# A change to a kernel

A Trainium2 kernel in Tile for eight cores. Each change is traced through the code before it is run; then its result is given, and at the end why.

## The inputs

From the reference program:

~~~python
kernel_name = 'mk_vit_tower_postln_d1_tok_img256_r4_409163'
~~~

The reference program's inputs, by name, type and shape, before any split over the cores:

~~~text
x: bfloat16 [8, 64, 128, 64]
L0_tok_W: bfloat16 [64, 1152]
L0_ffn_router_w: bfloat16 [8, 64]
L0_ffn_w1: bfloat16 [8, 64, 64]
L0_ffn_b1: bfloat16 [8, 64]
L0_ffn_w2: bfloat16 [8, 64, 64]
L0_ffn_b2: bfloat16 [8, 64]
~~~

## The kernel

This version passes the check below.

~~~python
import math
import numpy as np
import concourse.bass as bass
from concourse import mybir
F32 = mybir.dt.float32
BF = mybir.dt.bfloat16
AF = mybir.ActivationFunctionType
OP = mybir.AluOpType
AX = mybir.AxisListType
ALL = [list(range(8))]
C = 64
NT = 8
E = 8
OW = 65
VW = 66
NORM_FLOOR = 1e-24
LN_EPS = 1e-5
LN_SHIFT = 24
SYM = (1, 2, 3)
def input_shard_spec():
    return {"x": (("core_a", "core_b", "hbm"), None, None, None)}
def bc(ap, n):
    k = len(ap.shape)
    return ap.unsqueeze(k).to_broadcast([*ap.shape, n])
def dft_rows():
    import ml_dtypes
    p, f = np.arange(16), np.arange(9)
    ang = 2 * np.pi * np.outer(f, p) / 16
    d = np.concatenate([np.cos(ang), -np.sin(ang)]) / 4.0
    hi = d.astype(ml_dtypes.bfloat16)
    lo = (d - hi.astype(np.float64)).astype(ml_dtypes.bfloat16)
    rows = np.zeros((4, 32, 2, 16), ml_dtypes.bfloat16)
    rows[:, :18, 0], rows[:, :18, 1] = hi, lo
    return rows.reshape(128, 32)
def kernel(tc, ins, outs):
    nc = tc.nc
    x, W = ins["x"], ins["L0_tok_W"]
    rw, w1, b1, w2, b2 = (ins["L0_ffn_" + k] for k in ("router_w", "w1", "b1", "w2", "b2"))
    out = outs[0]
    dft = nc.inline_tensor(dft_rows(), name="dft_rows")
    pid = nc.partition_id()
    pool_pid = nc.gpsimd.partition_id()
    with (
        tc.tile_pool(name="const", bufs=1) as cp,
        tc.tile_pool(name="work", bufs=1) as wp,
        tc.tile_pool(name="e", bufs=6) as ep,
        tc.tile_pool(name="pss", bufs=2, space=bass.MemoryType.PSUM) as pss,
        tc.tile_pool(name="pso", bufs=1, space=bass.MemoryType.PSUM) as pso,
    ):
        nc.scalar.preload_act_table_set("natural_log_exp_and_others")
        wr = cp.tile([128, 16, C], BF, name="wr")
        wv = W[:, :].rearrange("(g d) (r c) -> g r d c", g=4, c=C)
        dsb = cp.tile([128, 2, 16], BF, name="dsb")
        nc.gpsimd.dma_start(out=dsb[:].rearrange("p a b -> p (a b)"), in_=dft[:, :])
        for g in range(4):
            (nc.sync if g % 2 == 0 else nc.scalar).dma_start(out=wr[32 * g : 32 * g + 18], in_=wv[g])
        xt = wp.tile([128, 72, C], BF, name="xt")
        for a, b in ((0, 24), (24, 48), (48, 72)):
            bb = min(b, 64)
            nc.sync.dma_start(out=xt[0:64, a:b, :], in_=x[0, :, a:b, :])
            nc.scalar.dma_start(out=xt[64:128, a:bb, :], in_=x[0, :, 64 + a : 64 + bb, :])
        w1d = cp.tile([128, E, C], BF, name="w1d")
        w1v = w1[:, :, :].rearrange("e d h -> d e h")
        w2p = cp.tile([128, 4, C], BF, name="w2p")
        b2s = cp.tile([8, C], BF, name="b2s")
        b1r = cp.tile([4, 128], BF, name="b1r")
        rwr = cp.tile([8, 2, C], BF, name="rwr")
        warm = cp.tile([128, 512], BF, name="warm")
        nc.vector.memset(warm[:], 0.0)
        eps = cp.tile([128, 1], F32, name="eps")
        nc.vector.memset(eps[:], LN_EPS * 2.0**LN_SHIFT)
        shift = cp.tile([128, 1], F32, name="shift")
        nc.vector.memset(shift[:], 0.5 * LN_SHIFT * math.log(2.0))
        vm = wp.tile([128, NT, VW], BF, name="vm")
        nc.vector.memset(vm[:, :, C : C + 1], 5.0)
        idt = cp.tile([128, 128], BF, name="idt")
        nc.gpsimd.memset(idt[:], 0.0)
        nc.gpsimd.affine_select(
            out=idt[:], in_=idt[:], compare_op=OP.not_equal, fill=1.0, base=0, pattern=[[-1, 128]], channel_multiplier=1
        )
        send = [wp.tile([128, 8, 4 * OW], BF, name=f"send{b}") for b in range(2)]
        for b in range(2):
            nc.gpsimd.memset(send[b][:], 0.0)
        nc.gpsimd.dma_start(out=w1d[0:64], in_=w1v)
        nc.gpsimd.dma_start(out=w1d[64:128], in_=w1v)
        nc.gpsimd.dma_start(out=w2p[:], in_=w2[:, :, :].rearrange("(k e) h d -> (e h) k d", e=2))
        nc.gpsimd.dma_start(out=b2s[:], in_=b2[:, :])
        nc.gpsimd.dma_start(out=b1r[:], in_=b1[:, :].rearrange("(k e) h -> k (e h)", e=2))
        nc.gpsimd.dma_start(out=rwr[:, 0, :], in_=rw[:, :])
        nc.gpsimd.dma_start(out=rwr[:, 1, :], in_=rw[:, :])
        res2 = cp.tile([128, C], BF, name="res2")
        nc.gpsimd.tensor_add(out=res2[:], in0=idt[:, 0:64], in1=idt[:, 64:128])
        nc.gpsimd.tensor_scalar(out=res2[:], in0=res2[:], scalar1=2.0, scalar2=1.0, op0=OP.mult, op1=OP.mult)
        sel = cp.tile([8, E, C], BF, name="sel")
        nc.gpsimd.tensor_copy(sel[:], bc(idt[0:8, 0:8], C))
        def rsqrt(dst, src, bias=0.0):
            nc.scalar.activation(dst, src, AF.Ln, scale=float(2**LN_SHIFT), bias=bias)
            nc.scalar.activation(dst, dst, AF.Exp, scale=-0.5, bias=shift[:])
        h = wp.tile([128, NT, C], F32, name="h")
        f = wp.tile([128, NT, C], F32, name="f")
        ss = wp.tile([128, NT], F32, name="ss")
        rn = wp.tile([128, NT], F32, name="rn")
        mx = wp.tile([128, NT], F32, name="mx")
        negm = wp.tile([128, NT], F32, name="negm")
        em = wp.tile([128, NT], F32, name="em")
        sq = wp.tile([128, NT, C], F32, name="sq")
        vp = wp.tile([128, NT, OW], BF, name="vp")
        ftd = wp.tile([128, NT, 128], BF, name="ftd")
        mine = wp.tile([128, 4, 128], BF, name="mine")
        def ks(ap, hf):
            return ap.rearrange("p (a k) d -> p a k d", a=2)[:, :, 2 * hf : 2 * hf + 2]
        def ks2(ap, hf):
            return ap.rearrange("p (a k) -> p a k", a=2)[:, :, 2 * hf : 2 * hf + 2]
        def keep_warm(n, tag="ro"):
            wps = pso.tile([128, 512], F32, name="wps", tag=tag)
            for _ in range(n):
                nc.tensor.matmul(wps[:], lhsT=warm[:, 0:128], rhs=warm[:], start=True, stop=True)
        weff = cp.tile([128, 16, C], BF, name="weff")
        xq = wp.tile([128, 8, 9, C], BF, name="xq")
        def fold():
            psw = [pss.tile([128, 2, 512], F32, name="psw", tag="s") for _ in range(2)]
            for d in range(16):
                for part in range(2):
                    for g in range(4):
                        rows = slice(32 * g, 32 * g + 18)
                        nc.tensor.matmul(
                            psw[g // 2][0:64, g % 2, d * 16 : d * 16 + 16],
                            lhsT=wr[rows, d, :],
                            rhs=dsb[rows, part, :],
                            start=(part == 0),
                            stop=(part == 1),
                        )
            for g2 in range(2):
                src = psw[g2][0:64, :, 0:256].rearrange("c g (d p) -> c p g d", p=16)
                for hf in range(2):
                    dst = weff[64 * hf : 64 * hf + 64, :, 32 * g2 : 32 * g2 + 32].rearrange(
                        "c p (g d) -> c p g d", g=2
                    )
                    if hf == 0 and g2 == 0:
                        nc.vector.tensor_copy(dst, src)
                    else:
                        nc.scalar.copy(dst, src)
        def regroup(m0, m1):
            if m1 == 9:
                nc.vector.tensor_copy(xt[64:128, 64:72, :], xt[64:128, 63:64, :].to_broadcast([64, 8, C]))
            nc.vector.tensor_copy(
                xq[:, :, m0:m1, :], xt[:, 8 * m0 : 8 * m1, :].rearrange("c (m q) v -> c q m v", q=8)
            )
        def embed(hf):
            psh = pss.tile([128, 2, 8, C], F32, name="psh", tag="s")
            for kk in range(2):
                for p in range(16):
                    for th in range(2):
                        rows = slice(th * 64, th * 64 + 64)
                        m0 = 2 * (2 * hf + kk) + p // 8
                        nc.tensor.matmul(
                            psh[:, th, kk, :],
                            lhsT=xq[rows, p % 8, m0 : m0 + 2, :].rearrange("c m v -> c (m v)"),
                            rhs=weff[rows, p, :],
                            start=(p == 0),
                            stop=(p == 15),
                        )
            return psh[:, :, 0:2, :]
        def square(hf, hp):
            nc.scalar.activation(ks(sq[:], hf), hp, AF.Square)
            nc.vector.reduce_sum(out=ks2(ss[:], hf), in_=ks(sq[:], hf), axis=AX.X)
            nc.vector.tensor_scalar_max(ks2(ss[:], hf), ks2(ss[:], hf), NORM_FLOOR)
            rsqrt(ks2(rn[:], hf), ks2(ss[:], hf))
        def normalize(hf, hp):
            nc.vector.tensor_mul(ks(vm[:, :, 0:C], hf), hp, bc(ks2(rn[:], hf), C))
            nc.scalar.copy(ks(h[:], hf), hp)
        def flip(hf):
            pst = pso.tile([128, 2, 2, 128], BF, name="pst", tag=("t", "y0")[hf])
            for th in range(2):
                for k in range(2):
                    for u in range(2):
                        nc.tensor.transpose(
                            pst[64 * u : 64 * u + 64, th, k, :], vm[:, 4 * th + 2 * hf + k, 0:C], idt[:]
                        )
            nc.vector.tensor_copy(
                ftd[:].rearrange("p (a k) d -> p a k d", a=2)[:, :, 2 * hf : 2 * hf + 2], pst[:]
            )
        fall = wp.tile([128, 8, 512], BF, name="fall")
        vall = wp.tile([128, 8, NT * VW], BF, name="vall")
        frel = [wp.tile([128, 4, 128], BF, name=f"frel{d}") for d in SYM]
        fswap = [wp.tile([128, 4, 128], BF, name=f"fswap{d}") for d in SYM]
        f4 = wp.tile([128, NT, 128], BF, name="f4")
        v4 = wp.tile([128, NT, VW], BF, name="v4")
        def pull(d, eng, me):
            slot = bass.ds((me + d) % 8, 1)
            eng.dma_start(
                out=frel[d - 1][:].rearrange("p q t -> p (q t)"), in_=fall[:, slot, :].rearrange("p r f -> p (r f)")
            )
        def pull_swapped(d):
            slot = bass.ds((pid + d) % 8, 1)
            for up in range(2):
                nc.sync.dma_start(
                    out=fswap[d - 1][64 * up : 64 * up + 64].rearrange("p q t -> p (q t)"),
                    in_=fall[64 - 64 * up : 128 - 64 * up, slot, :].rearrange("p r f -> p (r f)"),
                )
        negm4 = wp.tile([128, NT], F32, name="negm4")
        em4 = wp.tile([128, NT], F32, name="em4")
        vp4 = wp.tile([128, NT, OW], BF, name="vp4")
        oacc = wp.tile([128, NT, OW], F32, name="oacc")
        ysave = [wp.tile([128, 4, OW], F32, name=f"ysave{d}") for d in SYM]
        units, state = [], {}
        def unit(d, *blocks):
            units.append((d, blocks))
            return len(units) - 1
        own = [unit(0, (t, 0), (t, 1)) for t in range(NT)]
        wide = {d: [unit(d, (t, 0), (t, 1)) for t in range(4)] for d in SYM}
        tall = {(d, c): [unit(d, (t, c), (t + 1, c)) for t in (4, 6)] for d in SYM for c in range(2)}
        four = [[unit(4, (t, c), (t + 1, c)) for t in (0, 2, 4, 6)] for c in range(2)]
        def qk(n):
            d, blocks = units[n]
            sc = pss.tile([128, 1024], F32, name="sc", tag="s")
            for u, (t, c) in enumerate(blocks):
                rows = slice(64 * u, 64 * u + 64)
                if d in (0, 4):
                    mov = ftd[rows, 4 * c : 4 * c + 4, :]
                else:
                    mov = (frel if u == c else fswap)[d - 1][rows]
                nc.tensor.matmul(
                    sc[:, 512 * u : 512 * u + 512],
                    lhsT=(f4 if d == 4 else ftd)[rows, t, :],
                    rhs=mov.rearrange("p q t -> p (q t)"),
                    start=True,
                    stop=True,
                )
            e = ep.tile([128, NT, 128], BF, name="e")
            ef = e[:].rearrange("p c t -> p (c t)")
            bias = negm4 if d == 4 else negm
            if blocks[0][0] == blocks[1][0]:
                t = blocks[0][0]
                nc.scalar.activation(ef, sc[:], AF.Exp, bias=bias[:, t : t + 1])
            else:
                for u, (t, c) in enumerate(blocks):
                    cols = slice(512 * u, 512 * u + 512)
                    nc.scalar.activation(ef[:, cols], sc[:, cols], AF.Exp, bias=bias[:, t : t + 1])
            state[n] = [e, None]
        def sums(c, total):
            return [pso.tile([128, 4, OW], F32, name=f"y{c}", tag=f"y{c}"), 0, total]
        def columns(n, acc):
            d, blocks = units[n]
            e = state[n][0]
            for u, (t, c) in enumerate(blocks):
                y = acc[c]
                for o in range(4):
                    nc.tensor.matmul(
                        y[0][:, o, :],
                        lhsT=e[:, 4 * u + o, :],
                        rhs=(vp4 if d == 4 else vp)[:, t, :],
                        start=(y[1] == 0),
                        stop=(y[1] >= y[2] - 4),
                        skip_group_check=True,
                    )
                    y[1] += 1
        def turn(n):
            e = state[n][0]
            tp = pso.tile([128, NT, 128], BF, name="tp", tag="t")
            for c in range(NT):
                nc.tensor.transpose(tp[:, c, :], e[:, c, :], idt[:])
            et = ep.tile([128, NT, 128], BF, name="et")
            nc.vector.tensor_copy(et[:], tp[:])
            state[n][1] = et
        def rows_(n):
            d, blocks = units[n]
            et = state[n][1]
            one = blocks[0][0] == blocks[1][0]
            ro = pso.tile([128, 2, OW], F32, name="ro", tag="ro")
            for u, (t, c) in enumerate(blocks):
                for o in range(4):
                    k = 4 * c + o
                    nc.tensor.matmul(
                        ro[:, 0 if one else u, :],
                        lhsT=et[:, 4 * u + o, :],
                        rhs=vall[:, bass.ds((pid + d) % 8, 1), k * VW : k * VW + OW].rearrange("p r w -> p (r w)"),
                        start=(u == 0 and o == 0),
                        stop=(o == 3 and (u == 1 or not one)),
                        skip_group_check=True,
                    )
            for u in range(1 if one else 2):
                t = blocks[u][0]
                nc.vector.scalar_tensor_tensor(
                    out=oacc[:, t, :], in0=ro[:, u, :], scalar=em[:, t : t + 1], in1=oacc[:, t, :], op0=OP.mult, op1=OP.add
                )
        def slot(b, d):
            return send[b][:, bass.ds((pid + d) % 8, 1), :].rearrange("p r w -> p (r w)")
        def process(pair, acc, late, between=(), close=None, mid=None, early=False):
            a, b = pair
            turn(a)
            if late is not None:
                rows_(late)
            columns(a, acc)
            for n in between[:1]:
                qk(n)
            columns(b, acc)
            if mid is not None:
                mid()
            if early:
                close()
            turn(b)
            rows_(a)
            if close is not None and not early:
                close()
            for n in between[1:]:
                qk(n)
        b1t = cp.tile([128, 4], F32, name="b1t")
        rwt = cp.tile([128, 8], BF, name="rwt")
        got = [wp.tile([128, 8, 4 * OW], BF, name=f"got{b}") for b in range(2)]
        u = wp.tile([128, NT, C], F32, name="u")
        h1 = wp.tile([128, NT, C], F32, name="h1")
        hl = wp.tile([128, NT, 2, C], BF, name="hl")
        stat6 = wp.tile([128, NT, 6], F32, name="stat6")
        mv = wp.tile([128, NT, 2], F32, name="mv")
        rstd = wp.tile([128, NT], F32, name="rstd")
        ht = [wp.tile([128, 512], BF, name=f"ht{b}") for b in range(2)]
        g = [wp.tile([128, 4, 512], BF, name=f"g{b}") for b in range(2)]
        g2 = [wp.tile([128, 4, 512], BF, name=f"g2{b}") for b in range(2)]
        lg = wp.tile([128, NT, E], F32, name="lg")
        top = wp.tile([128, NT, 8], F32, name="top")
        pr = wp.tile([128, NT, E], F32, name="pr")
        den = wp.tile([128, NT, E], F32, name="den")
        keep = wp.tile([128, NT, E], F32, name="keep")
        tot = wp.tile([128, NT], F32, name="tot")
        two = wp.tile([128, NT], F32, name="two")
        comb = wp.tile([128, NT, E], BF, name="comb")
        ct = [wp.tile([8, 512], BF, name=f"ct{b}") for b in range(2)]
        cen = wp.tile([128, NT, C], F32, name="cen")
        zo = wp.tile([128, 2, 4 * C], BF, name="zo")
        full = [wp.tile([128, 8, 4 * C], BF, name=f"full{b}") for b in range(2)]
        half = [slice(0, 4), slice(4, 8)]
        def small_weights():
            pt = pso.tile([128, 1024], BF, name="pt", tag="ro")
            nc.tensor.transpose(pt[:, 0:4], b1r[:], idt[0:4, 0:4])
            nc.tensor.transpose(pt[:, 4:12], rwr[:].rearrange("e r d -> e (r d)"), idt[0:8, 0:8])
            nc.vector.tensor_copy(b1t[:], pt[:, 0:4])
            nc.vector.tensor_copy(rwt[:], pt[:, 4:12])
        def exchange(b):
            with tc.collective(replica_groups=ALL, shared_outs=[got[b][:]], sems=1) as cc:
                cc.remote_dma_broadcast_einops(
                    got[b][:], send[b][:], remote_sem=cc.sems[0], rearrange="R p S f -> S p R f"
                )
                cc.wait_inc(cc.sems[0], 16, acquire=[got[b][:]])
        def combine(b, y):
            for d in SYM:
                nc.tensor.matmul(
                    y[0][:].rearrange("p o w -> p (o w)"),
                    lhsT=idt[:],
                    rhs=got[b][:, bass.ds((pid + 8 - d) % 8, 1), :].rearrange("p r w -> p (r w)"),
                    start=False,
                    stop=(d == SYM[-1]),
                    skip_group_check=True,
                )
            nc.vector.tensor_add(out=oacc[:, half[b], :], in0=oacc[:, half[b], :], in1=y[0][:])
        def blend(b):
            s = half[b]
            nc.vector.tensor_mul(u[:, s], f[:, s], oacc[:, s, C : C + 1].to_broadcast([128, 4, C]))
            nc.vector.tensor_add(out=u[:, s], in0=u[:, s], in1=oacc[:, s, 0:C])
        def squares(b):
            for t in range(4 * b, 4 * b + 4):
                nc.scalar.activation(sq[:, t], u[:, t], AF.Square, accum_out=ss[:, t : t + 1])
        def floor(b):
            s = half[b]
            nc.vector.scalar_tensor_tensor(
                out=two[:, s], in0=oacc[:, s, C], scalar=NORM_FLOOR, in1=oacc[:, s, C], op0=OP.mult, op1=OP.mult
            )
            nc.vector.tensor_max(ss[:, s], ss[:, s], two[:, s])
        def stats(src, b):
            s = half[b]
            for t in range(4):
                nc.vector.bn_stats(out=stat6[:, 4 * b + t, :], in_=src[:, t, :])
            for t in range(4):
                nc.vector.bn_aggr(out=mv[:, 4 * b + t, :], in_=stat6[:, 4 * b + t, :])
        def residual(b):
            s = half[b]
            eng = nc.gpsimd if b == 0 else nc.vector
            eng.tensor_mul(u[:, s], u[:, s], bc(rn[:, s], C))
            eng.tensor_add(out=u[:, s], in0=u[:, s], in1=h[:, s])
        def center(src, b, eng=nc.vector):
            s = half[b]
            eng.tensor_sub(out=cen[:, s], in0=src, in1=mv[:, s, 0:1].to_broadcast([128, 4, C]))
        def scale_rows(b):
            s = half[b]
            eng = nc.gpsimd if b == 0 else nc.vector
            eng.tensor_mul(h1[:, s], cen[:, s], bc(rstd[:, s], C))
            eng.tensor_copy(hl[:, s, 0, :], h1[:, s])
            eng.tensor_sub(out=hl[:, s, 1, :], in0=h1[:, s], in1=hl[:, s, 0, :])
        def tokens(b):
            psx = pso.tile([128, 4, 128], BF, name="psx", tag="t")
            for t in range(4):
                nc.tensor.transpose(psx[:, t, :], hl[:, 4 * b + t].rearrange("p r d -> p (r d)"), idt[:])
            nc.vector.tensor_copy(
                ht[b][:].rearrange("p (t a v) -> p t a v", a=2, v=C),
                psx[:].rearrange("p t w -> p (t w)").rearrange("p (a t v) -> p t a v", a=2, v=C),
            )
        def route_in(b):
            s = half[b]
            psl = pso.tile([128, 4, E], F32, name="psl", tag="ro")
            for t in range(4):
                nc.tensor.matmul(
                    psl[:, t, :], lhsT=ht[b][:, t * 128 : t * 128 + 128], rhs=rwt[:], start=True, stop=True
                )
            nc.vector.tensor_copy(lg[:, s], psl[:])
            for t in range(4 * b, 4 * b + 4):
                nc.vector.max(out=top[:, t, :], in_=lg[:, t, :])
            nc.vector.tensor_sub(out=pr[:, s], in0=lg[:, s], in1=top[:, s, 0:1].to_broadcast([128, 4, E]))
            nc.vector.tensor_tensor(
                out=keep[:, s], in0=lg[:, s], in1=top[:, s, 1:2].to_broadcast([128, 4, E]), op=OP.is_ge
            )
        def route_exp(b):
            s = half[b]
            if b == 0:
                nc.scalar.activation(pr[:, s], pr[:, s], AF.Exp)
            else:
                nc.scalar.activation(pr[:, s], pr[:, s], AF.Tanh, scale=0.5)
        def route_out(b):
            s = half[b]
            if b == 1:
                nc.vector.tensor_scalar(
                    out=den[:, s], in0=pr[:, s], scalar1=-1.0, scalar2=1.0, op0=OP.mult, op1=OP.add
                )
                nc.vector.reciprocal(den[:, s], den[:, s])
                nc.vector.scalar_tensor_tensor(
                    out=pr[:, s], in0=pr[:, s], scalar=1.0, in1=den[:, s], op0=OP.add, op1=OP.mult
                )
            nc.vector.tensor_mul(keep[:, s], keep[:, s], pr[:, s])
            nc.vector.reduce_sum(out=tot[:, s], in_=pr[:, s], axis=AX.X)
            nc.vector.reduce_sum(out=two[:, s], in_=keep[:, s], axis=AX.X)
        def route_end(b):
            s = half[b]
            nc.vector.scalar_tensor_tensor(
                out=two[:, s], in0=tot[:, s], scalar=1e-12, in1=two[:, s], op0=OP.mult, op1=OP.max
            )
            nc.vector.reciprocal(two[:, s], two[:, s])
            nc.vector.tensor_mul(comb[:, s], keep[:, s], bc(two[:, s], E))
        def route_turn(b):
            psc = pso.tile([8, 4, 128], BF, name="psc", tag="t")
            for t in range(4):
                nc.tensor.transpose(psc[:, t, :], comb[:, 4 * b + t, :], idt[:])
            return psc
        def route_keep(b, psc):
            nc.vector.tensor_copy(ct[b][:], psc[:].rearrange("p t w -> p (t w)"))
        def hidden_in(b, kk):
            psg = pss.tile([128, 2, 512], F32, name="psg", tag="s")
            for i in range(2):
                k = 2 * kk + i
                nc.tensor.matmul(
                    psg[:, i, :],
                    lhsT=w1d[:, 2 * k : 2 * k + 2, :].rearrange("d e h -> d (e h)"),
                    rhs=ht[b][:],
                    start=True,
                    stop=True,
                )
            return psg
        def hidden_out(b, kk, psg, steps):
            for i in steps:
                k = 2 * kk + i
                nc.scalar.activation(g[b][:, k, :], psg[:, i, :], AF.Gelu, bias=b1t[:, k : k + 1])
        pb = [wp.tile([128, 4, 512], BF, name=f"pb{b}") for b in range(2)]
        def spread(b, kk, tags=None):
            if tags is None:
                psb = pss.tile([128, 2, 512], F32, name="psb", tag="s")
                dst = [psb[:, i, :] for i in range(2)]
            else:
                dst = [pso.tile([128, 512], F32, name="psb1", tag=tag)[:] for tag in tags]
            for i in range(2):
                k = 2 * kk + i
                nc.tensor.matmul(
                    dst[i],
                    lhsT=sel[:, 2 * k : 2 * k + 2, :].rearrange("d e h -> d (e h)"),
                    rhs=ct[b][:],
                    start=True,
                    stop=True,
                )
            return dst
        def keep_weights(b, kk, psb, i):
            nc.scalar.copy(pb[b][:, 2 * kk + i, :], psb[i])
        def weigh(b, k, eng, psb=None):
            src = pb[b][:, k, :] if psb is None else psb[k % 2]
            eng.tensor_mul(g2[b][:, k, :], g[b][:, k, :], src)
        def second(b, psy, steps):
            for n in steps:
                left, right = (
                    (g2[b][:, n], w2p[:, n, :]) if n < 4 else ((ht[b], res2[:]) if n == 4 else (ct[b], b2s[:]))
                )
                for t in range(4):
                    nc.tensor.matmul(
                        psy[:, t, :],
                        lhsT=left[:, t * 128 : t * 128 + 128],
                        rhs=right,
                        start=(n == 4 and t == 0),
                        stop=(n == steps[-1]),
                        skip_group_check=True,
                    )
        def final(b):
            nc.vector.tensor_mul(
                zo[:, b].rearrange("p (t d) -> p t d", d=C), cen[:, half[b]], bc(rstd[:, half[b]], C)
            )
        with tc.manual_schedule(
            engines={
                mybir.EngineType.PE,
                mybir.EngineType.Activation,
                mybir.EngineType.DVE,
                mybir.EngineType.Pool,
            }
        ):
            keep_warm(8)
            fold()
            regroup(0, 3)
            regroup(3, 6)
            keep_warm(4)
            hp0 = embed(0)
            regroup(6, 9)
            hp1 = embed(1)
            square(0, hp0)
            normalize(0, hp0)
            square(1, hp1)
            flip(0)
            keep_warm(4)
            normalize(1, hp1)
            nc.vector.tensor_mul(mx[:], ss[:], rn[:])
            nc.vector.scalar_tensor_tensor(
                out=negm[:], in0=mx[:], scalar=-1.0, in1=rn[:], op0=OP.mult, op1=OP.mult
            )
            nc.vector.tensor_copy(vm[:, :, C + 1 : C + 2], negm[:].unsqueeze(2))
            flip(1)
            keep_warm(2)
            nc.vector.tensor_copy(mine[0:64], ftd[0:64, 0:4, :])
            nc.vector.tensor_copy(mine[64:128], ftd[64:128, 4:8, :])
            nc.scalar.activation(em[:], negm[:], AF.Exp, scale=-1.0)
            nc.vector.tensor_mul(vp[:], vm[:, :, 0:OW], bc(em[:], OW))
            with tc.collective(replica_groups=ALL, shared_outs=[fall[:], vall[:]], sems=2) as cc:
                cc.remote_dma_broadcast_einops(
                    fall[:], mine[:].rearrange("p q t -> p (q t)"), remote_sem=cc.sems[0], repeat="R p f -> S p R f"
                )
                cc.wait_inc(cc.sems[0], 16, acquire=[fall[:]])
                pull(1, nc.gpsimd, pool_pid)
                cc.remote_dma_broadcast_einops(
                    vall[:], vm[:].rearrange("p t w -> p (t w)"), remote_sem=cc.sems[1], repeat="R p f -> S p R f"
                )
                cc.wait_inc(cc.sems[1], 16, acquire=[vall[:]])
            pull_swapped(1)
            pull(2, nc.sync, pid)
            pull_swapped(2)
            pull(3, nc.sync, pid)
            pull_swapped(3)
            slot4 = bass.ds((pid + 4) % 8, 1)
            nc.sync.dma_start(out=v4[:].rearrange("p t w -> p (t w)"), in_=vall[:, slot4, :].rearrange("p r f -> p (r f)"))
            for up in range(2):
                for th in range(2):
                    nc.sync.dma_start(
                        out=f4[64 * up : 64 * up + 64, 4 * th : 4 * th + 4, :].rearrange("p q t -> p (q t)"),
                        in_=fall[64 * th : 64 * th + 64, slot4, :].rearrange("p r f -> p (r f)"),
                    )
            acc = [sums(0, 32), sums(1, 32)]
            ahead = own + wide[1][:2]
            qk(ahead[0])
            qk(ahead[1])
            for n in range(8):
                columns(own[n], acc)
                qk(ahead[n + 2])
                if n < 6:
                    keep_warm(1)
                if n == 0:
                    nc.vector.tensor_mul(f[:], h[:], bc(rn[:], C))
                if n == 1:
                    nc.vector.tensor_scalar(out=f[:], in0=f[:], scalar1=0.8, scalar2=1.0, op0=OP.mult, op1=OP.mult)
            for b in range(2):
                nc.vector.tensor_copy(oacc[:, half[b], :], acc[b][0][:])
            def keep_second(d, acc):
                nc.vector.tensor_copy(ysave[d - 1][:], acc[1][0][:])
            def send_first(d, acc):
                nc.vector.tensor_copy(slot(0, d), acc[0][0][:].rearrange("p o w -> p (o w)"))
            def send_second(d, y):
                nc.vector.tensor_add(
                    out=slot(1, d),
                    in0=y[0][:].rearrange("p o w -> p (o w)"),
                    in1=ysave[d - 1][:].rearrange("p o w -> p (o w)"),
                )
            late = None
            for d in SYM:
                acc = [sums(0, 32), sums(1, 16)]
                if d > 1:
                    for n in wide[d][2:]:
                        qk(n)
                process(wide[d][:2], acc, late, between=wide[d][2:] if d == 1 else ())
                if d > 1:
                    for n in tall[d, 0]:
                        qk(n)
                process(
                    wide[d][2:],
                    acc,
                    wide[d][1],
                    between=tall[d, 0] if d == 1 else (),
                    close=lambda: keep_second(d, acc),
                )
                if d == 2:
                    small_weights()
                    nc.vector.tensor_copy(negm4[:], v4[:, :, C + 1])
                    nc.scalar.activation(em4[:], negm4[:], AF.Exp, scale=-1.0)
                    nc.vector.tensor_mul(vp4[:], v4[:, :, 0:OW], bc(em4[:], OW))
                if d < 3:
                    for n in wide[d + 1][:2]:
                        qk(n)
                    process(tall[d, 0], acc, wide[d][3], close=lambda: send_first(d, acc))
                else:
                    qk(four[0][0])
                    qk(four[0][1])
                    process(
                        tall[d, 0],
                        acc,
                        wide[d][3],
                        between=four[0][2:],
                        close=lambda: send_first(d, acc),
                        early=True,
                    )
                late = tall[d, 0][1]
            exchange(0)
            y = [sums(0, 64), None]
            columns(four[0][0], y)
            columns(four[0][1], y)
            qk(tall[1, 1][0])
            columns(four[0][2], y)
            keep_warm(1)
            qk(tall[1, 1][1])
            columns(four[0][3], y)
            combine(0, y[0])
            blend(0)
            y = sums(1, 16)
            qk(tall[2, 1][0])
            squares(0)
            qk(tall[2, 1][1])
            process(tall[1, 1], [None, y], late, close=lambda: send_second(1, y), mid=lambda: floor(0))
            rsqrt(rn[:, half[0]], ss[:, half[0]])
            residual(0)
            y = sums(0, 16)
            qk(tall[3, 1][0])
            qk(tall[3, 1][1])
            process(
                tall[2, 1],
                [None, y],
                tall[1, 1][1],
                close=lambda: send_second(2, y),
                mid=lambda: stats(u[:, half[0]], 0),
            )
            y = sums(1, 16)
            qk(four[1][0])
            rsqrt(rstd[:, half[0]], mv[:, half[0], 1], bias=eps[:])
            qk(four[1][1])
            center(u[:, half[0]], 0, nc.gpsimd)
            scale_rows(0)
            process(
                tall[3, 1],
                [None, y],
                tall[2, 1][1],
                between=four[1][2:],
                close=lambda: send_second(3, y),
                early=True,
            )
            exchange(1)
            rows_(tall[3, 1][1])
            y = sums(0, 64)
            columns(four[1][0], [None, y])
            columns(four[1][1], [None, y])
            tokens(0)
            columns(four[1][2], [None, y])
            columns(four[1][3], [None, y])
            route_in(0)
            route_exp(0)
            combine(1, y)
            route_out(0)
            blend(1)
            squares(1)
            route_end(0)
            keep_warm(4, "y1")
            psc = route_turn(0)
            floor(1)
            rsqrt(rn[:, half[1]], ss[:, half[1]])
            route_keep(0, psc)
            psb01 = spread(0, 1)
            psg01 = hidden_in(0, 1)
            psb00 = spread(0, 0, ("y0", "y1"))
            keep_weights(0, 1, psb01, 0)
            keep_weights(0, 1, psb01, 1)
            residual(1)
            stats(u[:, half[1]], 1)
            rsqrt(rstd[:, half[1]], mv[:, half[1], 1], bias=eps[:])
            psg00 = hidden_in(0, 0)
            center(u[:, half[1]], 1)
            scale_rows(1)
            hidden_out(0, 1, psg01, (0, 1))
            hidden_out(0, 0, psg00, (0,))
            weigh(0, 2, nc.gpsimd)
            weigh(0, 3, nc.gpsimd)
            tokens(1)
            route_in(1)
            route_exp(1)
            hidden_out(0, 0, psg00, (1,))
            psg10 = hidden_in(1, 0)
            psg11 = hidden_in(1, 1)
            hidden_out(1, 0, psg10, (0, 1))
            hidden_out(1, 1, psg11, (0, 1))
            nc.scalar.preload_act_table_set("natural_log_exp_and_others")
            route_out(1)
            route_end(1)
            psc = route_turn(1)
            weigh(0, 0, nc.vector, psb00)
            route_keep(1, psc)
            weigh(0, 1, nc.vector, psb00)
            psy = [pso.tile([128, 4, C], F32, name="psy", tag=("ro", "y0")[b]) for b in range(2)]
            second(0, psy[0], (4, 5))
            psb10 = spread(1, 0)
            psb11 = spread(1, 1)
            second(0, psy[0], (2, 3, 0, 1))
            second(1, psy[1], (4, 5))
            keep_weights(1, 1, psb11, 0)
            keep_weights(1, 1, psb11, 1)
            weigh(1, 0, nc.vector, psb10)
            stats(psy[0][:], 0)
            rsqrt(rstd[:, half[0]], mv[:, half[0], 1], bias=eps[:])
            weigh(1, 1, nc.vector, psb10)
            center(psy[0][:], 0)
            final(0)
            weigh(1, 2, nc.vector)
            weigh(1, 3, nc.vector)
            second(1, psy[1], (0, 1, 2, 3))
            stats(psy[1][:], 1)
            rsqrt(rstd[:, half[1]], mv[:, half[1], 1], bias=eps[:])
            center(psy[1][:], 1)
            final(1)
        with tc.collective(replica_groups=ALL, shared_outs=[full[0][:], full[1][:]], sems=2) as cc:
            for b in range(2):
                cc.remote_dma_broadcast_einops(full[b][:], zo[:, b], remote_sem=cc.sems[b], repeat="R p f -> S p R f")
            for b in range(2):
                cc.wait_inc(cc.sems[b], 16, acquire=[full[b][:]])
        ov = out[:, :, :].rearrange("b (v h a t) d -> h a v b (t d)", v=64, h=2, a=2)
        for b in range(2):
            for a in range(2):
                eng = nc.sync if a == 0 else nc.scalar
                eng.dma_start(out=ov[b, a], in_=full[b][a * 64 : a * 64 + 64])
~~~

## The check

Each version is built for the chip and then run in the instruction-level simulator with its race detector on. The run must end, and the outputs must be finite and agree with the reference within bounds. A version can fail by a data race, a semaphore race, a deadlock, NaN or inf, wrong values, a read of memory that it has not written, or a refusal by the build. The simulator fills memory that was never written with NaN and refuses most reads of bytes that still belong to an earlier tile. Tile gives a tile its slot at its first write; tiles of one tag take their slots in the order in which the code first writes them, while other ready work may be reordered; a deadlock over slots is found when the kernel is built.

## Change 1, to the kernel above

~~~diff
--- before.py
+++ after.py
@@ -2,6 +2,8 @@
 import numpy as np
 import concourse.bass as bass
 from concourse import mybir
+from concourse.libnrt import PhysicalAddress
+from concourse.replica_groups import get_dma_mask_from_physical, logical_to_physical_core_id
 F32 = mybir.dt.float32
 BF = mybir.dt.bfloat16
 AF = mybir.ActivationFunctionType
@@ -32,6 +34,10 @@
     rows = np.zeros((4, 32, 2, 16), ml_dtypes.bfloat16)
     rows[:, :18, 0], rows[:, :18, 1] = hi, lo
     return rows.reshape(128, 32)
+def route(arm, rank):
+    dst = logical_to_physical_core_id(arm.logical - arm.logical % 8 + rank)
+    pa = PhysicalAddress.from_phys(dst)
+    return {"pid": pa.pnc, "routing_id": pa.rid}, get_dma_mask_from_physical(arm.pa.phys, dst)
 def kernel(tc, ins, outs):
     nc = tc.nc
     x, W = ins["x"], ins["L0_tok_W"]
@@ -730,10 +736,14 @@
             center(psy[1][:], 1)
             final(1)
         with tc.collective(replica_groups=ALL, shared_outs=[full[0][:], full[1][:]], sems=2) as cc:
-            for b in range(2):
-                cc.remote_dma_broadcast_einops(full[b][:], zo[:, b], remote_sem=cc.sems[b], repeat="R p f -> S p R f")
-            for b in range(2):
-                cc.wait_inc(cc.sems[b], 16, acquire=[full[b][:]])
+            for arm in tc.SwitchCoreId([mybir.EngineType.Pool], n=128):
+                me = arm.logical % 8
+                dst, mask = route(arm, 0)
+                for b in range(2):
+                    cc.remote_dma(full[b][:, me, :], zo[:, b], remote_sem=cc.sems[b], dma_engine_mask=mask, **dst)
+                if me == 0:
+                    for b in range(2):
+                        cc.wait_inc(cc.sems[b], 8 * bin(mask).count("1"), acquire=[full[b][:]])
         ov = out[:, :, :].rearrange("b (v h a t) d -> h a v b (t d)", v=64, h=2, a=2)
         for b in range(2):
             for a in range(2):
~~~

### Trace

1. Hunks in order.
 - Imports: `PhysicalAddress`, `get_dma_mask_from_physical` and `logical_to_physical_core_id` arrive as host-side names; no buffer is touched.
 - `route(arm, rank)`: a new Python helper that returns destination keywords (`pid`, `routing_id`) and an engine mask. It touches no memory.
 - Last collective: `remote_dma_broadcast_einops(full[b][:], zo[:, b], ...)` on every core becomes `cc.remote_dma(full[b][:, me, :], zo[:, b], ...)` to rank 0 alone. The fixed `wait_inc(cc.sems[b], 16, ...)` on every core becomes a wait under `if me == 0`, with value `8 * bin(mask).count("1")`. Buffers: `full[0]`, `full[1]`, `zo`; semaphores `cc.sems[0]` and `cc.sems[1]`. No PSUM bank, pool tag or tile shape changes.

2. Names in `route`. For `arm.logical` = 0, 3 and 7, `arm.logical - arm.logical % 8 + rank` with rank 0 gives 0. For `arm.logical` = 13 it gives 8. Every core of a group of eight therefore names the first core of its own group. The local dictionary key `"pid"` is a keyword for `remote_dma` and does not shadow the kernel's `pid`. The bodies of the three imported functions are not printed, nor is the signature of `remote_dma`, so their acceptance by the builder is left open.

3. Shapes. `full[b]` is `[128, 8, 4 * C]`, so `full[b][:, me, :]` with an integer `me` is `[128, 256]`. `zo` is `[128, 2, 256]`, so `zo[:, b]` is `[128, 256]`. Both are bf16 in SBUF. Destination bytes in a partition's row run from `me * 512` to `me * 512 + 511`: slot 0 covers 0..511, slot 4 covers 2048..2559, and slot 7 covers 3584..4095. The row is 8 * 256 * 2 = 4096 bytes, so the last slot ends exactly at the end. The partition is taken from dim 0, with all 128 present. Nothing runs out of the tile.

4. Do two senders collide in core 0's `full`? Each sender has a distinct `me` in 0..7, so its 512 bytes are its own, and the two values of `b` go to different tiles. The eight writes to a tile are disjoint. The slot order also matches the old pattern `"R p f -> S p R f"` if R is the sender, which agrees with other slots addressed as `(pid + d) % 8`.

5. Is `zo` ready? `final(0)` and `final(1)` write `zo[:, 0]` and `zo[:, 1]` on VectorE before the collective in program order, and the DMA names `zo[:, b]` as its source. Tile tracks that read after write. Those lines are unchanged.

6. Semaphore arithmetic on core 0. In the old version the wait is 16 for eight senders, which means 2 per sender. The new value is 8 times the number of bits in `mask`, computed in the arm of `me == 0`, hence from core 0 to itself.
 - With two bits it is 16; with sixteen bits it would be 128.
 - Question: do all eight senders use masks of the same size? Core 3's mask comes from `get_dma_mask_from_physical(arm.pa.phys, dst)` with a different source. If every mask has n bits and each engine posts one, core 0 receives 8n and the wait is met only when everything has landed.
 - If sizes differ by source, the wait would be too high (a hang) or too low.
 - The function is not printed, and the Trainium skill does not say what it returns. The point stays open as a secondary risk.

7. Can `sems[0]` be mixed up with `sems[1]`? Each `b` has its own semaphore, so increments of the first gather do not fill the count of the second. Using one semaphore for eight senders to one tile is safe only at the full count, because the Trainium skill, under DMA: Bandwidth & Descriptors, says an intermediate value does not tell which bytes have landed. At 8n, all have landed.

8. Now cores 1 to 7. Take core 3: its arm has `me = 3`. It issues `remote_dma(full[0][:, 3, :], zo[:, 0], ...)` and the same for `b = 1`, with rank 0 as the destination. The destination expression names `full`, but the write lands in core 0's SBUF. `if me == 0` is false, so core 3 has no wait and no acquire. Which instruction writes core 3's own `full[0]`? Before the change it was the other cores' broadcasts, including one from core 3. After the change no sender has a destination other than rank 0. No `memset`, copy or load names `full` anywhere else: its only uses are its allocation, the collective, and the final loop.

9. The reader on core 3. The lines below the switch are unchanged and are not inside any condition:
 `for b in range(2): for a in range(2): eng.dma_start(out=ov[b, a], in_=full[b][a * 64 : a * 64 + 64])`.
 - Trip `b=0, a=0`: partitions 0..63, all eight slots of `full[0]`, on the SP queue.
 - Trip `b=0, a=1`: partitions 64..127, on ACT.
 - Trips for `b=1`: the same with `full[1]`.
 So core 3 reads all 4096 bytes of each row of both tiles, none of it ever written there. The same holds for cores 1, 2, 4, 5, 6 and 7.

10. Could an earlier tile give those bytes a finite value? `full0` and `full1` are separately named tiles in pool `work` with `bufs=1`, and each name is used once, so no other tile of the same tag shares the slot. The bytes are fresh and hold the simulator's NaN fill. The DMA moves them as a plain bf16 copy, so NaN reaches `out` on seven cores.

11. Does anything make only core 0's `out` count? `input_shard_spec` shards `x` alone, by core. `ov` covers the whole `b (v h a t) d` output on each core, and every core stores it. No printed line restricts the comparison to core 0; that restriction would be the one way for this change to survive, and it is not on the page. Even then the seven cores' reads of unwritten bytes remain in the run.

12. Race look. On cores 1 to 7 nobody writes `full`, so its read there has no partner to race with. On core 0 the acquire precedes the output loads on SP and ACT, closed by `cc.wait_inc(cc.sems[b], ..., acquire=[full[b][:]])`. No clear of these semaphores is added in the printed lines.

13. Weighing. The certain fault is the unconditional output loop on cores 1..7 reading `full` that only core 0 receives; it shows as NaN stored to `out`. A complaint about unwritten memory is the neighbouring name for the same fault. The mask count is a lesser risk, and so is the builder's treatment of a wait in only some arms. A pass would need only core 0's output to be judged. The forecast is that NaN appears in the outputs of the other cores.

Verdict before the run: it produces NaN or inf (chance of passing: 21 in 100).

### Result

The version read memory that it had not written, or went out of bounds.

~~~text
concourse.bass_interp.WorkerFailure: Worker process crashed during simulation: 5 (exit code 1), 7 (exit code 1)
Worker 5 raised RuntimeError: Attempt to read data for sbuf tensor full0_225 (id: 81) accessed memory that's uninitialized
(The other workers' errors are in this exception's `raised`, and on stderr.)
~~~

## Why change 1 failed

Another version passed the same check. Against the failing version:

~~~diff
--- before.py
+++ after.py
@@ -34,10 +34,12 @@
     rows = np.zeros((4, 32, 2, 16), ml_dtypes.bfloat16)
     rows[:, :18, 0], rows[:, :18, 1] = hi, lo
     return rows.reshape(128, 32)
-def route(arm, rank):
-    dst = logical_to_physical_core_id(arm.logical - arm.logical % 8 + rank)
+def route(arm, rank, sender=None):
+    chip = arm.logical - arm.logical % 8
+    src = arm.pa.phys if sender is None else logical_to_physical_core_id(chip + sender)
+    dst = logical_to_physical_core_id(chip + rank)
     pa = PhysicalAddress.from_phys(dst)
-    return {"pid": pa.pnc, "routing_id": pa.rid}, get_dma_mask_from_physical(arm.pa.phys, dst)
+    return {"pid": pa.pnc, "routing_id": pa.rid}, get_dma_mask_from_physical(src, dst)
 def kernel(tc, ins, outs):
     nc = tc.nc
     x, W = ins["x"], ins["L0_tok_W"]
@@ -559,6 +561,8 @@
                         out=f4[64 * up : 64 * up + 64, 4 * th : 4 * th + 4, :].rearrange("p q t -> p (q t)"),
                         in_=fall[64 * th : 64 * th + 64, slot4, :].rearrange("p r f -> p (r f)"),
                     )
+            for b in range(2):
+                nc.gpsimd.memset(full[b][:], 0.0)
             acc = [sums(0, 32), sums(1, 32)]
             ahead = own + wide[1][:2]
             qk(ahead[0])
@@ -739,11 +743,12 @@
             for arm in tc.SwitchCoreId([mybir.EngineType.Pool], n=128):
                 me = arm.logical % 8
                 dst, mask = route(arm, 0)
+                total = sum(bin(route(arm, 0, r)[1]).count("1") for r in range(8))
                 for b in range(2):
                     cc.remote_dma(full[b][:, me, :], zo[:, b], remote_sem=cc.sems[b], dma_engine_mask=mask, **dst)
                 if me == 0:
                     for b in range(2):
-                        cc.wait_inc(cc.sems[b], 8 * bin(mask).count("1"), acquire=[full[b][:]])
+                        cc.wait_inc(cc.sems[b], total, acquire=[full[b][:]])
         ov = out[:, :, :].rearrange("b (v h a t) d -> h a v b (t d)", v=64, h=2, a=2)
         for b in range(2):
             for a in range(2):
~~~

The change sends `zo` only to rank 0. Each arm calls `cc.remote_dma(full[b][:, me, :], zo[:, b], ...)` with the destination from `route(arm, 0)`, so the write lands in the SBUF of the group's first core. On the other seven cores nothing writes `full[0]` or `full[1]`.

The loop below, `eng.dma_start(out=ov[b, a], in_=full[b][a * 64 : a * 64 + 64])`, stands outside any condition and runs on every core. On core 4 its `b = 0` trips read `full0`, all eight slots of it, and the message names `full0_225` on worker 5. The errors of other workers are not printed. The check's rule, that unwritten memory may as a rule not be read, decides the case. The same loop passed before because the broadcasts filled every receiver's eight slots.

`nc.gpsimd.memset(full[b][:], 0.0)` removes the error. It gives the seven cores defined zeros to store, not the gathered result. Since that version passes, the check likely judges only the first core's `out`; the comparison is not printed.

On a chip (not run) this read would copy whatever SBUF holds into the seven cores' `out`. Core 0's result does not depend on it, so for the judged output likely only the checker objects.

The trace in hindsight. The cause was right but the predicted symptom was not. Steps 8 and 9 decided it: only rank 0 receives, and every core stores `full`. Step 10 is false in "NaN reaches `out` on seven cores": the simulator refused the read of `full0_225` before any output was compared. Step 13 repeats this with "it shows as NaN stored to `out`", and ranked the true message second.

Step 11's doubt is settled in part: zeros on seven cores pass, so their `out` is likely not judged. Its claim that this restriction is "the one way for this change to survive" is false, because the refused read ends the run whatever is compared. Step 6 left the size of each sender's mask open because its function is not printed, and this result does not settle it. The passing version does not carry that risk: `total` sums the eight senders' masks. Step 13's other risk, a wait in only some arms, is none: where the arms join, the other arms' count is padded up to core 0's, so the seven cores' reads go ahead, and a count writes no bytes into `full`.

To carry over. When a broadcast to all cores becomes a gather to one, list every later read of the receive buffer that still runs on all cores, and check who writes it on the cores that no longer receive. Here the simulator refuses a DMA read of unwritten SBUF outright, before any NaN can reach an output.
